# Vector-engine group-norm statistics split into a per-slot part and an aggregation part, with the per-slot part interleaved into the two residual-update loops

A Trainium2 kernel in raw Bass, reviewed for correctness before it was run.

## The reference

~~~python
import numpy as np
import jax
import jax.numpy as jnp
def _softmax(x, axis=-1):
    return jax.nn.softmax(x, axis=axis)
def _gelu(x):
    return jax.nn.gelu(x, approximate=True)
def _silu(x):
    return jax.nn.silu(x)
def _sigmoid(x):
    return jax.nn.sigmoid(x)
def _layernorm(x, axis=-1, eps=1e-05):
    m = jnp.mean(x, axis=axis, keepdims=True)
    v = jnp.var(x, axis=axis, keepdims=True)
    return (x - m) / jnp.sqrt(v + eps)
def _scatter_add(tgt, idx, src, axis=0):
    return tgt.at[idx].add(src)
def _segment_sum(src, seg, n):
    return jax.ops.segment_sum(src, seg, n)
kernel_name = 'mk_conv_preact_d4_conv_nhwc128_r2_4ae4ec'
def setup_inputs(seed: int=0):
    np.random.seed(seed)
    _w = jnp.asarray
    def _rec_inputs():
        import jax
        import jax.numpy as jnp
        _gk = jax.random.key(seed)
        x = -0.000125 + 0.9999 * jax.random.normal(jax.random.fold_in(_gk, 1), (32, 32, 32, 64), jnp.float32)
        return x
    x = _rec_inputs()
    def _L0_conv_setup():
        import jax, jax.numpy as jnp
        import numpy as np
        BN_EPS = 1e-05
        key = jax.random.key(seed)
        k1, k2, k3 = jax.random.split(key, 3)
        B, IN, NEST, P2, OUT = (32, 32, 32, 64, 32)
        ini = float(np.sqrt(3.0 / OUT / IN))
        A = jax.random.normal(k1, (B, IN, NEST, P2), dtype=jnp.float32)
        P1 = jax.random.uniform(k2, (NEST, OUT, IN), dtype=jnp.float32, minval=-ini, maxval=ini)
        P3 = jax.random.uniform(k3, (NEST, OUT, IN), dtype=jnp.float32, minval=-ini, maxval=ini)
        gamma = jnp.ones((OUT,), dtype=jnp.float32)
        beta = jnp.zeros((OUT,), dtype=jnp.float32)
        return {'A': A, 'P1': P1, 'P3': P3, 'gamma': gamma, 'beta': beta, 'permutation_size1': NEST, 'permutation_size2': P2, 'BATCH_SIZE': B}
    _L0_conv_all = _L0_conv_setup()
    _L0_conv_in = {k: v for k, v in _L0_conv_all.items() if k in ('P1', 'P3', 'gamma', 'beta')}
    del _L0_conv_all
    def _L1_conv_setup():
        import jax, jax.numpy as jnp
        import numpy as np
        H = 64
        def dense(x, W, b):
            return jax.nn.silu(x @ W + b)
        def mlp2(x, Ws, bs):
            h = dense(x, Ws[0], bs[0])
            return dense(h, Ws[1], bs[1])
        def residual(x, Ws, bs):
            return x + mlp2(x, Ws, bs)
        key = jax.random.key(seed)
        ks = jax.random.split(key, 7)
        B, N = (4, 128)
        scale = 1.0 / np.sqrt(H)
        kemb = jax.random.normal(ks[0], (B, N, N, H), dtype=jnp.float32)
        emb_W = jax.random.normal(ks[1], (3, 2, H, H), dtype=jnp.float32) * scale
        emb_b = jnp.zeros((3, 2, H), dtype=jnp.float32)
        mult_W = jax.random.normal(ks[2], (2, 2, H, H), dtype=jnp.float32) * scale
        mult_b = jnp.zeros((2, 2, H), dtype=jnp.float32)
        out_W = jax.random.normal(ks[3], (2, H, H), dtype=jnp.float32) * scale
        out_b = jnp.zeros((2, H), dtype=jnp.float32)
        return {'kemb': kemb, 'emb_W': emb_W, 'emb_b': emb_b, 'mult_W': mult_W, 'mult_b': mult_b, 'out_W': out_W, 'out_b': out_b}
    _L1_conv_all = _L1_conv_setup()
    _L1_conv_in = {k: v for k, v in _L1_conv_all.items() if k in ('emb_W', 'emb_b', 'mult_W', 'mult_b', 'out_W', 'out_b')}
    del _L1_conv_all
    def _L2_conv_setup():
        import jax
        import jax.numpy as jnp
        import numpy as np
        from jax import lax
        B, L, A, C = (32, 64, 32, 64)
        KT = 3
        key = jax.random.key(seed)
        k1, k2, k3 = jax.random.split(key, 3)
        x = jax.random.normal(k1, (B, L, A, C), dtype=jnp.float32)
        W = jax.random.normal(k2, (C, C, KT, 1), dtype=jnp.float32) * (1.0 / np.sqrt(C * KT))
        b = jax.random.normal(k3, (C,), dtype=jnp.float32) * 0.01
        return {'x': x, 'W': W, 'b': b}
    _L2_conv_all = _L2_conv_setup()
    _L2_conv_in = {k: v for k, v in _L2_conv_all.items() if k in ('W', 'b')}
    del _L2_conv_all
    def _L3_conv_setup():
        import jax, jax.numpy as jnp
        import numpy as np
        B, H, W, C = (16, 48, 48, 64)
        FOCAL_LEVEL = 3
        FOCAL_WINDOW = 3
        FOCAL_FACTOR = 2
        LN_EPS = 0.001
        def dwconv_same(x, k):
            return jax.lax.conv_general_dilated(x, k, window_strides=(1, 1), padding='SAME', dimension_numbers=('NHWC', 'HWIO', 'NHWC'), feature_group_count=x.shape[-1])
        key = jax.random.key(seed)
        ks = jax.random.split(key, 12)
        s = 0.02
        out_f = 2 * C + (FOCAL_LEVEL + 1)
        inp = {'x': jax.random.normal(ks[0], (B, H, W, C), dtype=jnp.float32), 'Wf': jax.random.normal(ks[1], (C, out_f), dtype=jnp.float32) * s, 'bf': jnp.zeros((out_f,), dtype=jnp.float32), 'Wh': jax.random.normal(ks[2], (C, C), dtype=jnp.float32) * s, 'bh': jnp.zeros((C,), dtype=jnp.float32), 'gamma': jnp.ones((C,), dtype=jnp.float32), 'beta': jnp.zeros((C,), dtype=jnp.float32), 'Wp': jax.random.normal(ks[3], (C, C), dtype=jnp.float32) * s, 'bp': jnp.zeros((C,), dtype=jnp.float32)}
        for l in range(FOCAL_LEVEL):
            kk = FOCAL_FACTOR * l + FOCAL_WINDOW
            inp[f'k{l}'] = jax.random.normal(ks[4 + l], (kk, kk, 1, C), dtype=jnp.float32) * s
        return inp
    _L3_conv_all = _L3_conv_setup()
    _L3_conv_in = {k: v for k, v in _L3_conv_all.items() if k in ('Wf', 'bf', 'k0', 'k1', 'k2', 'Wh', 'bh', 'gamma', 'beta', 'Wp', 'bp')}
    del _L3_conv_all
    return {'x': x, 'L0_conv_P1': _L0_conv_in['P1'], 'L0_conv_P3': _L0_conv_in['P3'], 'L0_conv_gamma': _L0_conv_in['gamma'], 'L0_conv_beta': _L0_conv_in['beta'], 'L1_conv_emb_W': _L1_conv_in['emb_W'], 'L1_conv_emb_b': _L1_conv_in['emb_b'], 'L1_conv_mult_W': _L1_conv_in['mult_W'], 'L1_conv_mult_b': _L1_conv_in['mult_b'], 'L1_conv_out_W': _L1_conv_in['out_W'], 'L1_conv_out_b': _L1_conv_in['out_b'], 'L2_conv_W': _L2_conv_in['W'], 'L2_conv_b': _L2_conv_in['b'], 'L3_conv_Wf': _L3_conv_in['Wf'], 'L3_conv_bf': _L3_conv_in['bf'], 'L3_conv_k0': _L3_conv_in['k0'], 'L3_conv_k1': _L3_conv_in['k1'], 'L3_conv_k2': _L3_conv_in['k2'], 'L3_conv_Wh': _L3_conv_in['Wh'], 'L3_conv_bh': _L3_conv_in['bh'], 'L3_conv_gamma': _L3_conv_in['gamma'], 'L3_conv_beta': _L3_conv_in['beta'], 'L3_conv_Wp': _L3_conv_in['Wp'], 'L3_conv_bp': _L3_conv_in['bp']}
def reference(x, L0_conv_P1, L0_conv_P3, L0_conv_gamma, L0_conv_beta, L1_conv_emb_W, L1_conv_emb_b, L1_conv_mult_W, L1_conv_mult_b, L1_conv_out_W, L1_conv_out_b, L2_conv_W, L2_conv_b, L3_conv_Wf, L3_conv_bf, L3_conv_k0, L3_conv_k1, L3_conv_k2, L3_conv_Wh, L3_conv_bh, L3_conv_gamma, L3_conv_beta, L3_conv_Wp, L3_conv_bp):
    import jax
    import jax.numpy as jnp
    def _L0_conv_ref(A, P1, P3, gamma, beta, permutation_size1, permutation_size2, BATCH_SIZE):
        import jax, jax.numpy as jnp
        import numpy as np
        BN_EPS = 1e-05
        A1 = jnp.einsum('noi,bint->bont', P1, A)
        A3 = jnp.einsum('noi,bin->bon', P3, A.mean(-1))
        x = A1 + 0.1 * A3[..., None]
        x = jax.nn.relu(x)
        mean = x.mean(axis=(0, 2, 3), keepdims=True)
        var = x.var(axis=(0, 2, 3), keepdims=True)
        xn = (x - mean) * jax.lax.rsqrt(var + BN_EPS)
        return xn * gamma[None, :, None, None] + beta[None, :, None, None]
    def _L1_conv_ref(kemb, emb_W, emb_b, mult_W, mult_b, out_W, out_b):
        import jax, jax.numpy as jnp
        import numpy as np
        H = 64
        def dense(x, W, b):
            return jax.nn.silu(x @ W + b)
        def mlp2(x, Ws, bs):
            h = dense(x, Ws[0], bs[0])
            return dense(h, Ws[1], bs[1])
        def residual(x, Ws, bs):
            return x + mlp2(x, Ws, bs)
        self_message = mlp2(kemb, emb_W[0], emb_b[0])
        kemb_0 = mlp2(kemb, emb_W[1], emb_b[1])
        kemb_1 = mlp2(kemb, emb_W[2], emb_b[2])
        kemb_multed = jnp.einsum('bikh,bkjh->bijh', kemb_0, kemb_1)
        kemb_multed = residual(kemb_multed, mult_W[0], mult_b[0])
        kemb_multed = residual(kemb_multed, mult_W[1], mult_b[1])
        return residual(self_message * kemb_multed, out_W, out_b)
    def _L2_conv_ref(x, W, b):
        import jax
        import jax.numpy as jnp
        import numpy as np
        from jax import lax
        B, L, A, C = (32, 64, 32, 64)
        KT = 3
        length, n_agents = (x.shape[1], x.shape[2])
        xc = jnp.transpose(x, (0, 3, 1, 2))
        res = xc
        pad_t = (KT - 1) // 2
        y = lax.conv_general_dilated(xc, W, window_strides=(1, 1), padding=[(pad_t, pad_t), (0, 0)], dimension_numbers=('NCHW', 'OIHW', 'NCHW')) + b[None, :, None, None]
        agent_sum = jnp.sum(y, axis=3, keepdims=True)
        time_sum = jnp.sum(y, axis=2, keepdims=True)
        scale = (length + n_agents - 2) ** 0.5
        g = (agent_sum + time_sum - y) / scale
        out = jax.nn.relu(g + res)
        return jnp.transpose(out, (0, 2, 3, 1))
    def _L3_conv_ref(x, Wf, bf, k0, k1, k2, Wh, bh, gamma, beta, Wp, bp):
        import jax, jax.numpy as jnp
        import numpy as np
        B, H, W, C = (16, 48, 48, 64)
        FOCAL_LEVEL = 3
        FOCAL_WINDOW = 3
        FOCAL_FACTOR = 2
        LN_EPS = 0.001
        def dwconv_same(x, k):
            return jax.lax.conv_general_dilated(x, k, window_strides=(1, 1), padding='SAME', dimension_numbers=('NHWC', 'HWIO', 'NHWC'), feature_group_count=x.shape[-1])
        gelu = lambda t: jax.nn.gelu(t, approximate=False)
        y = jnp.einsum('bhwc,cd->bhwd', x, Wf) + bf
        q = y[..., :C]
        ctx = y[..., C:2 * C]
        gates = y[..., 2 * C:]
        ctx_all = jnp.zeros_like(ctx)
        for l, k in enumerate((k0, k1, k2)):
            ctx = gelu(dwconv_same(ctx, k))
            ctx_all = ctx_all + ctx * gates[..., l:l + 1]
        ctx_global = gelu(jnp.mean(ctx, axis=(1, 2), keepdims=True))
        ctx_all = ctx_all + ctx_global * gates[..., FOCAL_LEVEL:]
        modulator = jnp.einsum('bhwc,cd->bhwd', ctx_all, Wh) + bh
        x_out = q * modulator
        mu = jnp.mean(x_out, axis=-1, keepdims=True)
        var = jnp.mean(jnp.square(x_out - mu), axis=-1, keepdims=True)
        x_out = (x_out - mu) * jax.lax.rsqrt(var + LN_EPS) * gamma + beta
        x_out = jnp.einsum('bhwc,cd->bhwd', x_out, Wp) + bp
        return x_out
    def _gn(v, G=32, eps=1e-05):
        B_, H_, W_, C_ = v.shape
        g = v.reshape(B_, H_, W_, G, C_ // G)
        m = jnp.mean(g, axis=(1, 2, 4), keepdims=True)
        s = jnp.var(g, axis=(1, 2, 4), keepdims=True)
        return ((g - m) / jnp.sqrt(s + eps)).reshape(v.shape)
    def _ln_c(v, eps=1e-06):
        m = jnp.mean(v, axis=-1, keepdims=True)
        s = jnp.var(v, axis=-1, keepdims=True)
        return (v - m) / jnp.sqrt(s + eps)
    def _ln_t(v, eps=1e-05):
        m = jnp.mean(v, axis=-1, keepdims=True)
        s = jnp.var(v, axis=-1, keepdims=True)
        return (v - m) / jnp.sqrt(s + eps)
    def _to_tokens(v):
        B_, H_, W_, C_ = v.shape
        return v.reshape(B_, H_ * W_, C_)
    def _from_tokens(t, like):
        return t.reshape(like.shape)
    x = x + _L0_conv_ref(_gn(x), L0_conv_P1, L0_conv_P3, L0_conv_gamma, L0_conv_beta, 32, 64, 32)
    x = x + _L1_conv_ref(_gn(x), L1_conv_emb_W, L1_conv_emb_b, L1_conv_mult_W, L1_conv_mult_b, L1_conv_out_W, L1_conv_out_b)
    x = x + _L2_conv_ref(_gn(x), L2_conv_W, L2_conv_b)
    x = x + _L3_conv_ref(_gn(x), L3_conv_Wf, L3_conv_bf, L3_conv_k0, L3_conv_k1, L3_conv_k2, L3_conv_Wh, L3_conv_bh, L3_conv_gamma, L3_conv_beta, L3_conv_Wp, L3_conv_bp)
    return x
_drawn_inputs = setup_inputs
def setup_inputs(seed=0):
    import zlib
    import numpy as np
    out = dict(_drawn_inputs(seed))
    spreads = {'L0_conv_gamma': (1.0, 0.2),
     'L0_conv_beta': (0.0, 0.1),
     'L1_conv_emb_b': (0.0, 0.1),
     'L1_conv_mult_b': (0.0, 0.314),
     'L1_conv_out_b': (0.0, 0.1),
     'L3_conv_bf': (0.0, 0.406),
     'L3_conv_bh': (0.0, 0.1),
     'L3_conv_gamma': (1.0, 0.6),
     'L3_conv_beta': (0.0, 0.8),
     'L3_conv_bp': (0.0, 0.1)}
    factors = {'L0_conv_P3': 4.898,
     'L3_conv_k0': 8.0,
     'L3_conv_k1': 8.0,
     'L3_conv_k2': 64.0,
     'L3_conv_Wh': 8.0}
    for name, (base, spread) in spreads.items():
        noise = np.random.default_rng([zlib.crc32(name.encode()), seed]).standard_normal(out[name].shape)
        drawn = base * np.exp(spread * noise) if base else spread * noise
        out[name] = jnp.asarray(drawn.astype(out[name].dtype))
    for name, factor in factors.items():
        out[name] = (out[name] * factor).astype(out[name].dtype)
    return out
~~~

## The kernel before

This version passed the check below.

Parts that the change does not touch are left out, as marked.

~~~python
from contextlib import ExitStack
import concourse.bass as bass
from concourse import mybir
P = 128
F32 = mybir.dt.float32
BF16 = mybir.dt.bfloat16
ALU = mybir.AluOpType
ACT = mybir.ActivationFunctionType
AX = mybir.AxisListType
B, H, W, C = 32, 32, 32, 64
BH = 2
NS = B // BH
TOK = H * W
W4 = P // H
WB = W // W4
HALF = 512
EPS_GN = 1e-5
EPS_BN = 1e-5
EPS_LN = 1e-3
XCH = 4
NCH = B // XCH
NB8 = 8
OWN_CH = 1
POOL_X1 = 2
GS = 4
NG = NS // GS
COLS = WB * B
LEVELS = 3
KERNELS = (3, 5, 7)
UCH = 8
RING = 2
NU = C // UCH
NJ = 3 * W4
UH = 2 * H - 1
WIN = H * UCH
BAND = NJ * UH * UCH
QP = 32
SUB = UCH * COLS // 1024
NSTEP = LEVELS * NU
NHS = 2 * NS
PROJ_EARLY = 4
PROJ_BEFORE = 8
STAGES = 5
PEELED = 6
# ... lines 45 to 54 left out
def conv_steps(engine, step):
    per = [16 * len(band_parts(l)) for l in range(LEVELS)]
    in_pair = sum(per)
    loads = [0, 0]
    def known(l, cu, n, ready, prev):
        loads[n % 2] += per[l]
        step(l, cu, n, loads[n % 2], n % 2, ready, prev)
    known(0, 0, 0, None, None)
    known(1, 0, 1, 0, None)
# ... lines 64 to 88 left out
def conv_preact_kernel(nc, x, P1, P3, bn_gamma, bn_beta, emb_W, emb_b, mult_W, mult_b, out_W, out_b,
                       cW, cb, Wf, bf, k0, k1, k2, Wh, bh_, ln_gamma, ln_beta, Wp, bp, out):
    band_dram = nc.dram_tensor("band_tables", (LEVELS, NU, W4, BAND), F32, kind="Internal")
    ctx = ExitStack()
    with ctx:
        def sb(name, shape, dt=F32):
            return ctx.enter_context(nc.sbuf_tensor(name, shape, dt))
        named = {}
        def sem(name):
            if name not in named:
                named[name] = ctx.enter_context(nc.semaphore(name))
            return named[name]
        XB = sb("XB", [P, NS * TOK])
        WK = sb("WK", [P, 24 * TOK])
        RG = sb("RG", [P, RING, NJ * WIN])
        WT = sb("WT", [P, 19, P])
        WCG = sb("WCG", [P, P + 8])
        ROWB = sb("ROWB", [P, 2 * P + P + 8], BF16)
# ... lines 107 to 112 left out
        BC = sb("BC", [P, 24])
        st = sb("st", [P, GS, 12])
        mv = sb("mv", [P, GS, 2])
        me = sb("me", [P, 2, GS])
        gm = sb("gm", [P, 4, GS])
        TMP = sb("TMP", [P, HALF])
        me4 = sb("me4", [P, 2, NS])
        gm4 = sb("gm4", [P, 4, NS])
        sd = sb("sd", [P, 2, 8])
# ... lines 122 to 129 left out
        ps = ctx.enter_context(nc.psum_tensor("ps", [P, 8, HALF], F32))
# ... lines 131 to 133 left out
        WE, WM, WO, WC, WQ, WHI, CEN, WPI = 0, 6, 10, 12, 15, 16, 17, 18
        GFL = gates[:, :, :].rearrange("p l n -> p (l n)")
        SUMS = [ps[:, i, 0:B // 2] for i in range(2)]
        XA = XB[:, :].rearrange("p (b k c) -> p b k c", b=B, k=WB)
        AF = WK[:, 0:B * WB * C]
        AV = AF.rearrange("p (s k g c) -> p g s k c", g=BH, s=NS, k=WB)
        def A(b0, n, k=slice(0, WB)):
            return AV[:, b0 // NS, b0 % NS:b0 % NS + n, k, :]
        SWB = WK[:, 16384:18432]
        SWQ = WK[:, 22528:24576]
        RSTDE = SWB
        SQ = [WK[:, 18432 + 2048 * i:20480 + 2048 * i] for i in range(2)]
        MEANE = WK[:, 22528:24576]
        RGF = RG[:, :, :].rearrange("p r n -> p (r n)")
        P1N, P3N, P1T, P3T = (RGF[:, 1024 * i:1024 * (i + 1)].rearrange("p (k m) -> p k m", k=WB) for i in range(4))
        CWN = RGF[:, 4096:4096 + 3 * P].rearrange("p (t m) -> p t m", t=3)
        CWR = RGF[:, 4480:4480 + 3 * C]
        SUMA = RGF[:, 4672:4672 + B * WB].rearrange("p (b k) -> p b k", b=B)
        BAND_SB = WK[:, 0:2 * BAND].rearrange("p (l n) -> p l n", l=2)
        TAPS = (0, 9, 34, 83)
        KT = WK[:, 12096:12096 + TAPS[LEVELS] * UCH]
        ROWF = TMP[:, 0:392]
        ROWR = GFL[:, 0:392]
        meanm = GFL[:, 784:784 + P]
        ROWH = GFL[:, 392:784].bitcast(BF16).rearrange("p (a n) -> p a n", a=2)
# ... lines 159 to 162 left out
        G = RGF[:, 0:4096].rearrange("p (s n) -> p s n", s=GS)
        E1, HA, HBF, SELF, K0T, K1T = (buf(i) for i in range(6))
        M, T1, Z = K0T, HBF, K1T
        HBR = HBF.rearrange("p s n -> p (s n)").rearrange("p (h s w) -> p h s w", h=H, s=GS)
        HA0 = K1T
        HBR0 = E1.rearrange("p s n -> p (s n)").rearrange("p (h s w) -> p h s w", h=H, s=GS)
        HAR = HA.rearrange("p s n -> p (s n)").rearrange("p (w s h) -> p w s h", w=W, s=GS)
        XBS = XB[:, :].rearrange("p (s n) -> p s n", s=NS)
        CTX = WK[:, 0:16384]
        G4 = K1T
        CT = [WK[:, 16384 + 2048 * l:18432 + 2048 * l] for l in range(LEVELS)]
        RSUM = WK[:, 22528:24576]
        GLOB = CT[0]
        def ctxv(b, c=C):
            return b.rearrange("p (g c n) -> p g c n", g=BH, c=c)
        MBT, QT, XO, SQT, XR, OT = ([WK[:, 18432 + 1024 * i + HALF * j:18432 + 1024 * i + HALF * (j + 1)] for j in range(2)]
                                    for i in range(6))
        def xcy(hh):
            return ps[:, 4 + 2 * hh:6 + 2 * hh, :].rearrange("p a n -> p (a n)").rearrange("p (t i m) -> p t i m", t=4, i=2)
        AS, TG, G4B = ([RGF[:, 1024 * i + HALF * j:1024 * i + HALF * (j + 1)] for j in range(2)] for i in range(3))
        block = ctx.enter_context(nc.Block())
        @block.sync
        def _(sp):
# ... lines 186 to 222 left out
            load_weights("row_loaded", lambda bh, p: (
                (ROWF[:, at:at + src.shape[0]], bass.AP(tensor=src.tensor, offset=src.offset, ap=[[0, P], [1, src.shape[0]]]))
                for at, src in ((C * bh, emb_b[1, 1]), (P + C * bh, emb_b[2, 1]), (2 * P + C * bh, bf[C:2 * C]),
                                (3 * P + 4 * bh, bf[2 * C:2 * C + 4]))))
# ... lines 227 to 239 left out
            sp.wait_ge(sem("band_stored"), 16 * (LEVELS - 1) * W4)
            sp.wait_ge(sem("x3_ready"), NS)
            def load_bands(l, cu, n):
                slot = n % RING
                if n >= RING:
                    sp.wait_ge(sem("conv_mm"), SUB * n - SUB * (RING - 1))
                for j, w0, w1 in band_parts(l):
                    src = bass.AP(tensor=band_dram.ap().tensor,
                                  offset=((l * NU + cu) * W4 + w0) * BAND + (j * UH + H - 1) * UCH,
                                  ap=[[BAND, w1 - w0], [-UCH, H], [1, WIN]])
# ... lines 250 to 254 left out
            def store(item):
                if item(4):
                    s, hh, low = item(4)
                    sp.wait_ge(sem("ot_ready"), 2 * s + hh + 1)
                    for bh in range(BH):
                        dst = out.rearrange("(g s) h (a q t) c -> g s a h q (t c)", g=BH, a=2, q=W4)
                        sp.dma_start(dst[bh, bass.ds(s, 1), hh, :, :, :].rearrange("o h q n -> (o h) q n"),
                                     OT[hh][:, 256 * bh:256 * (bh + 1)]).then_inc(sem(f"stored{hh}"), 16)
            half_slots(sp, store)
# ... lines 264 to 266 left out
        def _(pool):
# ... lines 268 to 329 left out
            def global_context(item):
                if item(0):
                    s, hh, low = item(0)
                    t = TG[hh].rearrange("p (k g c) -> p k g c", k=4, g=BH)
                    one = bass.ds(s, 1)
                    g_b = gl[:, :, :, one].rearrange("p g c o -> p o g c").to_broadcast([P, 4, BH, C])
                    t_b = gt[:, 4 * hh:4 * hh + 4, :, one].to_broadcast([P, 4, BH, C])
# ... lines 337 to 346 left out
        def _(act):
            for l, (kk, k) in enumerate(zip(KERNELS, (k0, k1, k2))):
                for w in range(W4):
                    src = bass.AP(tensor=k.tensor, offset=k.offset + (kk * kk - 1) * C,
                                  ap=[[UCH, NU], [-C, kk * kk], [1, UCH]])
                    act.dma_start(KT[QP * w:QP * w + NU, UCH * TAPS[l]:UCH * TAPS[l + 1]].rearrange("p (t c) -> p t c", c=UCH),
# ... lines 353 to 384 left out
            def to_channels(slots):
                for s in slots:
                    act.wait_ge(sem("xt_mm"), s + 1)
                    act.wait_ge(sem("x1_ready"), X1_D[min(2 * s + 1, NS - 1)])
                    act.wait_ge(sem("x1_pool"), X1_P[min(2 * s + 1, NS - 1)])
                    nc.scalar.activation(XBS[:, s, :].rearrange("p (h a k) -> p k a h", h=H, a=W4),
                                         unit(s % 4).rearrange("p (k a h) -> p k a h", k=WB, a=W4),
                                         ACT.Copy).then_inc(sem("xt_out_a"), 1)
# ... lines 393 to 405 left out
            def embed_silu(g):
                silu("s1", g, slot(HA), EB + 0)
                silu("k1", g, lambda u: HBR[:, :, u, :], EB + 2, src=lambda v: v.rearrange("p (h w) -> p h w", h=H),
                     free=("x2_ready", "all", GS * (g - 1)))
                silu("s2", g, slot(SELF), EB + 1)
                silu("l1", g, lambda u: HAR[:, :, u, :], EB + 4, src=lambda v: v.rearrange("p (h w) -> p w h", h=H))
# ... lines 412 to 428 left out
            def project_out(s0, s1):
                if s0 == 0:
                    act.wait_ge(sem("x2_ready"), GS * NG)
                for n in range(2 * s0, 2 * s1):
                    s, k = n // 2, 4 * (n % 2)
# ... lines 434 to 452 left out
            products_silu(NG - 1, False)
            def gelu(l, cu, n, loads, odd, ready, prev):
                for j in range(SUB):
                    act.wait_ge(sem("conv_mm"), SUB * n + j + 1)
# ... lines 457 to 468 left out
            def tail(item):
# ... lines 470 to 483 left out
                if item(3):
                    s, hh, low = item(3)
                    if low >= 2:
                        act.wait_ge(sem("xres_mm"), 2 * s + hh - 1)
                    xg = XBS[:, bass.ds(s, 1), :].rearrange("p o (h a w) -> p (o h) a w", h=H, a=2)[:, :, hh, :]
                    nc.scalar.activation(XR[hh].rearrange("p (h w) -> p h w", h=H), xg, ACT.Identity,
                                         bias=BC[:, PB2:PB2 + 1]).then_inc(sem("xr_ready"), 1)
# ... lines 491 to 500 left out
            half_slots(act, tail)
        @block.vector
        def _(dve):
            count = [0]
            def link(ins):
                count[0] += 1
                ins.then_inc(sem("dve_chain"), 1)
                dve.wait_ge(sem("dve_chain"), count[0])
            def take_wait(column):
                nc.vector.memset(small[:, column:column + 1], 0.0)
            TS, TT, STT = nc.vector.tensor_scalar, nc.vector.tensor_tensor, nc.vector.scalar_tensor_tensor
            cp = nc.vector.tensor_copy
            nc.vector.memset(ones[:, :], 1.0).then_inc(sem("ones_set"), 1)
            nc.vector.memset(onesb[:, :], 1.0).then_inc(sem("ones_set"), 1)
            nc.vector.memset(BC[:, 22:23], EPS_LN).then_inc(sem("eps_set"), 1)
            link(nc.vector.memset(meanm[:, :], 0.0))
            link(nc.vector.memset(meanm[0:C, 0:C], 1.0 / C))
            nc.vector.memset(meanm[C:P, C:P], 1.0 / C).then_inc(sem("dve_chain"), 1)
            count[0] += 1
            dve.wait_ge(sem("ident_set"), 1)
            dve.wait_ge(sem("dve_chain"), count[0])
            TT(WT[:, CEN, :], ident[:, :], meanm[:, :], ALU.subtract).then_inc(sem("mats_set"), 1)
            link(nc.vector.tensor_reduce(xh[:, 0, 0:2, :].rearrange("p a b -> p (a b)"),
                                         ident[:, :].rearrange("p (g j) -> p g j", j=2), AX.X, ALU.add))
            TS(pairm[:, :].rearrange("p (g j) -> p g j", j=2),
               xh[:, 0, 0:2, :].rearrange("p a (b o) -> p (a b) o", o=1).to_broadcast([P, 64, 2]), 0.5, None, ALU.mult
               ).then_inc(sem("mats_set"), 1)
            link(nc.vector.tensor_reduce(xh[:, 1, 0, :], ident[:, :].rearrange("p (a h) -> p h a", a=W4), AX.X, ALU.add))
            cp(rowm[:, :].rearrange("p (a h) -> p a h", a=W4), xh[:, 1, 0:1, :].to_broadcast([P, W4, H])
               ).then_inc(sem("mats_set"), 1)
            swb = SWB.rearrange("p (b c) -> p b c", b=B)
            for ch in range(NCH):
                dve.wait_ge(sem(f"x_loaded{ch}"), 16 * W4)
                nc.vector.tensor_reduce(swb[:, XCH * ch:XCH * (ch + 1), :],
                                        XA[:, XCH * ch:XCH * (ch + 1), :, :].rearrange("p b k c -> p b c k"),
                                        AX.X, ALU.add).then_inc(sem("swb_ready"), 1)
                dve.wait_ge(sem("sq_ready"), ch + 1)
                nc.vector.tensor_reduce(SWQ[:, XCH * C * ch:XCH * C * (ch + 1)].rearrange("p (b c) -> p b c", b=XCH),
                                        SQ[ch % 2].rearrange("p (b k c) -> p b c k", b=XCH, k=WB),
                                        AX.X, ALU.add).then_inc(sem("sq_used"), 1)
# ... lines 541 to 559 left out
            for ch in range(NCH):
# ... lines 561 to 570 left out
                link(TT(a, a, r_b, ALU.mult))
                nc.vector.tensor_reduce(SUMA[:, b, :], a, AX.X, ALU.add).then_inc(sem("a_ready"), 1)
            dve.wait_ge(sem("row_loaded"), 16 * 8)
            link(nc.vector.memset(ROWB[:, :], 0.0))
            link(TS(ROWR, ROWF, 1.0 / 32, None, ALU.mult))
            link(cp(ROWB[0:32, :], ROWR[0:32, :]))
            link(cp(ROWH[:, 0, :], ROWR))
            link(TT(ROWR, ROWR, ROWH[:, 0, :], ALU.subtract))
            link(cp(ROWB[32:64, :], ROWR[32:64, :]))
            link(cp(ROWH[:, 1, :], ROWR))
            link(TT(ROWR, ROWR, ROWH[:, 1, :], ALU.subtract))
            cp(ROWB[64:96, :], ROWR[64:96, :]).then_inc(sem("rowb_set"), 1)
            dve.wait_ge(sem("early_loaded"), 16 * 6 * BH)
            for bh in range(BH):
                p = slice(C * bh, C * (bh + 1))
                cp(CWN[p, :, p], CWR[p, :].rearrange("p (i t) -> p t i", t=3)).then_inc(sem("cwn_ready"), 1)
            dve.wait_ge(sem("bn_loaded"), 16 * 2 * W4)
            dve.wait_ge(sem("relu_sq"), 16)
            link(nc.vector.tensor_reduce(small[:, 0:2], xs[:, 0:2, 0:16], AX.X, ALU.add))
            nc.vector.tensor_copy(small[:, 8:10], small[:, 0:2]).then_inc(sem("bnsum_ready"), 1)
            dve.wait_ge(sem("bn_mm"), 1)
            nbn = B * W * C
            link(TS(small[:, 0:2], ps[:, 0, 0:2], 1.0 / nbn, None, ALU.mult))
            link(TT(small[:, 2:3], small[:, 0:1], small[:, 0:1], ALU.mult))
            link(TT(small[:, 3:4], small[:, 1:2], small[:, 2:3], ALU.subtract))
            TS(small[:, 3:4], small[:, 3:4], 0.0, EPS_BN, ALU.max, ALU.add).then_inc(sem("bnvar_ready"), 1)
            dve.wait_ge(sem("bnrstd"), 1)
            link(TT(small[:, 5:6], small[:, 4:5], BC[:, BG:BG + 1], ALU.mult))
            link(TT(small[:, 7:8], small[:, 5:6], small[:, 0:1], ALU.mult))
            TT(small[:, 6:7], BC[:, BB:BB + 1], small[:, 7:8], ALU.subtract).then_inc(sem("bn_coef"), 1)
            scale = (H + W - 2) ** 0.5
            dve.wait_ge(sem("pt2_mm"), 1)
            TS(WT[:, WC:WC + 3, :].rearrange("p t m -> p (t m)"), ps[:, 6, 0:3 * P], 1.0 / scale, None, ALU.mult
               ).then_inc(sem("bc_ready"), 1)
            TS(BC[:, CB63:CB63 + 1], BC[:, CB:CB + 1], (H + W - 1) / scale, None, ALU.mult).then_inc(sem("bc_ready"), 1)
            dve.wait_ge(sem("pb_mm"), 1)
            TT(BC[:, PB2:PB2 + 1], ps[:, 7, 0:1], BC[:, PB:PB + 1], ALU.add).then_inc(sem("bc_ready"), 1)
            TS(WT[:, WPI, :], WT[:, WPI, :], BC[:, LG:LG + 1], None, ALU.mult).then_inc(sem("bc_ready"), 1)
            dve.wait_ge(sem("wpc_mm"), 1)
            cp(WT[:, WPI, :], ps[:, 5, 0:P]).then_inc(sem("bc_ready"), 1)
            def residual1(slots):
                for i in slots:
                    if i % 4 == POOL_X1:
                        continue
                    dve.wait_ge(sem("bn_applied"), i + 1)
                    v = AF[:, 1024 * i:1024 * (i + 1)].rearrange("p (k g c) -> p k g c", k=WB, g=BH)
                    TT(v, v, XA.rearrange("p (g s) k c -> p s k g c", g=BH)[:, i], ALU.add).then_inc(sem("x1_ready"), 1)
            def to_channels(slots):
                for s in slots:
                    dve.wait_ge(sem("xt_mm"), s + 1)
                    dve.wait_ge(sem("x1_ready"), X1_D[min(2 * s + 1, NS - 1)])
                    dve.wait_ge(sem("x1_pool"), X1_P[min(2 * s + 1, NS - 1)])
                    cp(XBS[:, s, :].rearrange("p (h a k) -> p k a h", h=H, a=W4),
                       unit(s % 4).rearrange("p (k a h) -> p k a h", k=WB, a=W4)).then_inc(sem("xt_out_d"), 1)
            residual1(range(0, NS // 2))
            to_channels((0, 2))
            dve.wait_ge(sem("xt_out_a"), 2)
            dve.wait_ge(sem("xt_out_d"), 2)
            def chain(name, base):
                n = [0]
                def lk(ins):
                    n[0] += 1
                    ins.then_inc(sem(name), 1)
                    dve.wait_ge(sem(name), base + n[0])
                return lk, n
            def norm_stats(first, lk, stat_count, to, ready):
                take_wait(30)
                for s in range(GS):
                    for j in range(2):
                        nc.vector.bn_stats(st[:, s, 6 * j:6 * j + 6],
                                           XBS[:, bass.ds(first + s, 1), HALF * j:HALF * (j + 1)].rearrange("p o n -> p (o n)")
                                           ).then_inc(sem("bn_stats"), 1)
                dve.wait_ge(sem("bn_stats"), stat_count)
                take_wait(31)
                for s in range(GS):
                    ins = nc.vector.bn_aggr(mv[:, s, :], st[:, s, :])
                lk(ins)
                lk(cp(to[:, 0, :], mv[:, :, 0]))
                lk(TT(to[:, 1, :], to[:, 0, :], to[:, 0, :], ALU.mult))
                TT(to[:, 1, :], to[:, 1, :], mv[:, :, 1], ALU.add).then_inc(sem(ready), 1)
            def norm_factors(lk, averages, gmv, var):
                lk(cp(gmv[:, 0:2, :], averages))
                lk(TT(gmv[:, 2, :], gmv[:, 0, :], gmv[:, 0, :], ALU.mult))
                lk(TT(gmv[:, 1, :], gmv[:, 1, :], gmv[:, 2, :], ALU.subtract))
                TS(gmv[:, 2, :], gmv[:, 1, :], 0.0, EPS_GN, ALU.max, ALU.add).then_inc(sem(var), 1)
            def averages(bank, n):
                return ps[:, bank, 0:2 * n].rearrange("p (a s) -> p a s", a=2)
            def norm_apply(first, n, dst, ready):
                dve.wait_ge(sem("gnrstd"), n)
                for s in range(GS):
                    TS(dst(s), XBS[:, bass.ds(first + s, 1), :].rearrange("p o n -> p (o n)"), gm[:, 0, s:s + 1],
                       gm[:, 3, s:s + 1], ALU.subtract, ALU.mult).then_inc(sem(ready), 1)
            def norm4_apply(s0, s1):
                for s in range(s0, s1):
                    if s >= GS:
                        dve.wait_ge(sem("proj_mm"), 2 * (s - GS) + 2)
                    TS(G4[:, s % GS, :].rearrange("p (k q h) -> p h k q", k=WB, h=H),
                       XBS[:, s, :].rearrange("p (h k q) -> p h k q", h=H, k=WB), gm4[:, 0, s:s + 1],
                       gm4[:, 3, s:s + 1], ALU.subtract, ALU.mult).then_inc(sem("g4_ready"), 1)
            def slots(b):
                return lambda s: b[:, s, :]
            def layers(g, lk, more, stat_count):
                first = g * GS
                nth = 2 * g + 2 if more else 2 * NG - 1
                if more:
                    norm_stats(first + GS, lk, stat_count + 2 * GS, me[:, :, :], "stats_ready")
                for u in range(GS):
                    dve.wait_ge(sem("ein_mm"), GS * g + u + 1)
                    e1 = E1.rearrange("p s n -> p (s n)").rearrange("p (j q) -> p q j", j=W)
                    cp(e1[:, 32 * u:32 * (u + 1), :], unit(u).rearrange("p (q j) -> p q j", j=W)
                       ).then_inc(sem("ein_out"), 1)
                if more:
                    dve.wait_ge(sem("coef_mm"), nth)
                    norm_factors(lk, averages(7, GS), gm[:, :, :], "gnvar")
                else:
                    dve.wait_ge(sem("coef4_mm"), 1)
                    norm_factors(lk, averages(7, NS - GS), gm4[:, :, 0:NS - GS], "gnvar4")
                for u in range(GS):
                    dve.wait_ge(sem("tr_mm"), GS * g + u + 1)
                    m = M.rearrange("p s (i j) -> p j s i", i=H)
                    cp(m[:, 8 * u:8 * (u + 1), :, :], unit(u).rearrange("p (j s i) -> p j s i", j=8, s=GS)
                       ).then_inc(sem("tr_out"), 1)
                if more:
                    norm_apply(first + GS, nth, slots(G), "g_ready")
                else:
                    dve.wait_ge(sem("gnrstd4"), 1)
                    norm4_apply(0, PROJ_EARLY)
                for u in range(GS):
                    dve.wait_ge(sem("m0b_out"), GS * g + u + 1)
                    TT(M[:, u, :], M[:, u, :], T1[:, u, :], ALU.add).then_inc(sem("res0"), 1)
                for u in range(GS):
                    dve.wait_ge(sem("m1b_out"), GS * g + u + 1)
                    dve.wait_ge(sem("res0"), GS * g + u + 1)
                    TT(M[:, u, :], M[:, u, :], T1[:, u, :], ALU.add).then_inc(sem("res1"), 1)
                    dve.wait_ge(sem("res1"), GS * g + u + 1)
                    TT(M[:, u, :], M[:, u, :], SELF[:, u, :], ALU.mult).then_inc(sem("z1_ready"), 1)
                for u in range(GS):
                    xg = XBS[:, bass.ds(first + u, 1), :].rearrange("p o n -> p (o n)")
                    dve.wait_ge(sem("ob_out"), GS * g + u + 1)
                    lk(TT(M[:, u, :], M[:, u, :], T1[:, u, :], ALU.add))
                    TT(xg, xg, M[:, u, :], ALU.add).then_inc(sem("x2_ready"), 1)
                dve.wait_ge(sem("x2_ready"), GS * g + GS)
                nth = 2 * g + 3 if more else 2 * NG
                stat_count = stat_count + (4 * GS if more else 2 * GS)
                G3, z3 = (E1, Z) if more else (G, M)
                norm_stats(first, lk, stat_count, me[:, :, :], "stats_ready")
                if not more:
                    norm4_apply(4, 6)
                dve.wait_ge(sem("coef_mm"), nth)
                norm_factors(lk, averages(0, GS), gm[:, :, :], "gnvar")
                norm_apply(first, nth, slots(G3), "g3_ready")
                if not more:
                    norm4_apply(6, 8)
                dve.wait_ge(sem("g3_ready"), GS * g + GS)
                g4 = G3.rearrange("p s (h w) -> p s h w", h=H)
                for u in range(GS):
                    nc.vector.tensor_reduce(xh[:, 1, u, :], g4[:, u].rearrange("p h w -> p w h"), AX.X, ALU.add)
                    ins = nc.vector.tensor_reduce(xs[:, u, :], g4[:, u], AX.X, ALU.add)
                lk(ins)
                TT(xh[:, 0], xh[:, 1], g4[:, :, H - 1, :], ALU.subtract).then_inc(sem("xh_ready"), 1)
                TT(xh[:, 2], xh[:, 1], g4[:, :, 0, :], ALU.subtract).then_inc(sem("xh_ready"), 1)
                if not more:
                    norm4_apply(8, PROJ_BEFORE)
                for u in range(GS):
                    TT(z3[:, u, :].rearrange("p (h w) -> p h w", h=H),
                       xs[:, u, :].rearrange("p (h o) -> p h o", o=1).to_broadcast([P, H, W]), g4[:, u], ALU.subtract
                       ).then_inc(sem("z_ready"), 1)
                dve.wait_ge(sem("t_out"), g + 1)
                dve.wait_ge(sem("xh_ready"), 2 * g + 2)
                dve.wait_ge(sem("z_ready"), GS * g + GS)
                for u in range(GS):
                    ins = TT(g4[:, u], g4[:, u], tt[:, u:u + 1, :].to_broadcast([P, H, W]), ALU.add)
                lk(ins)
                if not more:
                    norm4_apply(PROJ_BEFORE, NS - GS)
                for u in range(GS):
                    dve.wait_ge(sem("y_mm"), GS * g + u + 1)
                    TT(G3[:, u, :], unit(u), G3[:, u, :], ALU.add).then_inc(sem("y_out"), 1)
                dve.wait_ge(sem("y_out"), GS * g + 2 * GS)
                for u in range(GS):
                    xg = XBS[:, bass.ds(first + u, 1), :].rearrange("p o n -> p (o n)")
                    STT(out=xg, in0=G3[:, u, :], scalar=0.0, in1=xg, op0=ALU.max, op1=ALU.add).then_inc(sem("x3_ready"), 1)
                dve.wait_ge(sem("x3_ready"), GS * g + GS)
                norm_stats(first, lk, stat_count + 2 * GS, me4[:, :, bass.ds(first, GS)], "stats4_ready")
            lk, _ = chain("chain_first", 0)
            norm_stats(0, lk, 2 * GS, me[:, :, :], "stats_ready")
            dve.wait_ge(sem("coef_mm"), 1)
            norm_factors(lk, averages(0, GS), gm[:, :, :], "gnvar")
            norm_apply(0, 1, slots(G), "g_ready")
            residual1(range(NS // 2, NS))
            to_channels(range(4, NS, 2))
            dve.wait_ge(sem("xt_out_a"), NS // 2)
            dve.wait_ge(sem("xt_out_d"), NS // 2)
            dve.wait_ge(sem("l1_out"), GS)
            nc.vector.memset(small[:, 29:30], 0.0).then_inc(sem("y_out"), GS)
            CHAIN_B = 21
            with dve.Fori(0, NG - 1) as g:
                lk, n = chain("chain_b", g * CHAIN_B)
                layers(g, lk, True, 2 * GS + g * 6 * GS)
                assert n[0] == CHAIN_B, n[0]
            lk, n = chain("chain_b", (NG - 1) * CHAIN_B)
            layers(NG - 1, lk, False, 2 * GS + (NG - 1) * 6 * GS)
            dve.wait_ge(sem("coef4_mm"), 2)
            norm_factors(lk, averages(0, GS), gm4[:, :, NS - GS:NS], "gnvar4")
            dve.wait_ge(sem("gnrstd4"), 2)
            norm4_apply(NS - GS, NS)
            dve.wait_ge(sem("proj_out"), 2 * NS)
            def gate_and_add(l, cu, n, loads, odd, ready, prev):
                dve.wait_ge(sem("conv_out"), SUB * n + SUB)
                if not (isinstance(n, int) and n == 0):
                    dve.wait_ge(sem("gated"), n)
                v = ctxv(CT[l], UCH)
                a = CTX.rearrange("p (g u c n) -> p u g c n", g=BH, u=NU, c=UCH)[:, bass.ds(cu, 1)
                                                                                  ].rearrange("p o g c n -> p (o g) c n")
                gate = gates[:, l, :].rearrange("p (g o n) -> p g o n", g=BH, o=1)
                if l == 0:
                    TT(a, v, gate.to_broadcast([P, BH, UCH, COLS // BH]), ALU.mult).then_inc(sem("gated"), 1)
                elif l == 1:
                    for g in range(BH):
                        for j in range(2):
                            c = slice(4 * j, 4 * (j + 1))
                            t = TMP[:, :].rearrange("p (c n) -> p c n", c=4)
                            piece = 2 * g + j
                            if piece > 0:
                                dve.wait_ge(sem("tmp_added"), 3 * cu + piece)
                            TT(t, v[:, g, c, :], gate[:, g].to_broadcast([P, 4, COLS // BH]), ALU.mult
                               ).then_inc(sem("tmp_ready"), 1)
                            dve.wait_ge(sem("tmp_ready"), 4 * cu + (piece + 1))
                            TT(a[:, g, c, :], a[:, g, c, :], t, ALU.add
                               ).then_inc(sem("tmp_added" if piece < 3 else "gated"), 1)
                else:
                    for g in range(BH):
                        r = RSUM.rearrange("p (g u c s) -> p g u c s", g=BH, u=NU, c=UCH)[:, g, bass.ds(cu, 1)]
                        nc.vector.tensor_reduce(r.rearrange("p o c s -> p (o c) s"),
                                                v[:, g].rearrange("p c (k s) -> p c s k", s=NS), AX.X, ALU.add
                                                ).then_inc(sem("rsum_ready"), 1)
                    dve.wait_ge(sem("rsum_ready"), BH * cu + BH)
                    TT(v, v, gate.to_broadcast([P, BH, UCH, COLS // BH]), ALU.mult).then_inc(sem("ct2_gated"), 1)
                    dve.wait_ge(sem("ct2_gated"), cu + 1)
                    TT(a, a, v, ALU.add).then_inc(sem("gated"), 1)
            conv_steps(dve, gate_and_add)
            dve.wait_ge(sem("glob_out"), 2)
            def tail(item):
# ... lines 814 to 821 left out
                if item(4):
                    s, hh, low = item(4)
                    dve.wait_ge(sem("sd_ready"), 2 * s + hh + 1)
                    nc.vector.reciprocal(rs[:, hh, :], sd[:, hh, :]).then_inc(sem("rs_ready"), 1)
                    dve.wait_ge(sem("rs_ready"), 2 * s + hh + 1)
                    if low >= 2:
# ... lines 828 to 836 left out
                if item(0):
                    s, hh, low = item(0)
                    if low >= 2:
                        dve.wait_ge(sem("q_mm"), 2 * s + hh - 1)
                    one = bass.ds(s, 1)
                    xg = XBS[:, one, :].rearrange("p o (h a w) -> p (o h) a w", h=H, a=2)[:, :, hh, :]
                    TS(G4B[hh].rearrange("p (h w) -> p h w", h=H), xg, gm4[:, 0, one], gm4[:, 3, one],
                       ALU.subtract, ALU.mult).then_inc(sem("g4b_ready"), 1)
                if item(3):
                    s, hh, low = item(3)
                    dve.wait_ge(sem("sqt_ready"), 2 * s + hh + 1)
                    if low >= 1:
                        dve.wait_ge(sem("sd_ready"), 2 * s + hh)
                    nc.vector.tensor_reduce(vr[:, :], SQT[0].rearrange("p (n c) -> p n c", c=C), AX.X, ALU.add
                                            ).then_inc(sem("var_ready"), 1)
            half_slots(dve, tail)
        @block.tensor
        def _(pe):
# ... lines 855 to 874 left out
            for i in range(2):
                for j in range(2):
# ... lines 877 to 879 left out
                    for n in range(2):
                        last = mm(ps[:, (4, 0)[i] + 2 * j + n, :], ones[:, :],
                                  SQ[i][:, 1024 * j + HALF * n:1024 * j + HALF * (n + 1)])
                    last.then_inc(sem("spread_mm"), 1)
            pe.wait_ge(sem("meane_ready"), 2)
# ... lines 885 to 926 left out
            def coef(n, bank=0):
                pe.wait_ge(sem("stats_ready"), n)
                v = ps[:, bank, 0:2 * GS].rearrange("p (a s) -> p a s", a=2)
                mm(v, pairm[:, :], me[:, :, :]).then_inc(sem("coef_mm"), 1)
            def dense(stage, g, w, src, waits):
                for u in range(GS):
                    for name, all_slots, *back in waits:
                        pe.wait_ge(sem(name), GS * (g - 1 if back else g) + (GS if all_slots else u + 1))
                    for j in range(2):
                        last = mm(ps[:, 2 * u + j, :], WT[:, w, :], src[:, u, HALF * j:HALF * (j + 1)])
                    last.then_inc(sem(stage + "_mm"), 1)
            def dense_t(stage, g, w, row, src, waits):
# ... lines 939 to 956 left out
            def products(g):
                dense_t("l2", g, WE + 5, P, lambda i: HAR[:, i].rearrange("p s h -> p (s h)"),
                        [("y_out", False), ("l1_out", True)])
                k0 = K0T.rearrange("p s n -> p (s n)").rearrange("p (i q) -> p i q", i=H)
                k1 = K1T.rearrange("p s n -> p (s n)").rearrange("p (j q) -> p j q", j=W)
# ... lines 962 to 1019 left out
            def coef4(s0, s1, bank):
                pe.wait_ge(sem("stats4_ready"), s1 // GS)
                v = ps[:, bank, 0:2 * (s1 - s0)].rearrange("p (a s) -> p a s", a=2)
                mm(v, pairm[:, :], me4[:, :, s0:s1]).then_inc(sem("coef4_mm"), 1)
            def project(s0, s1):
                g4 = G4.rearrange("p s (k n) -> p s k n", k=WB)
                for n in range(2 * s0, 2 * s1):
# ... lines 1027 to 1030 left out
                    elif 2 * PROJ_BEFORE <= n < 2 * PROJ_BEFORE + 4:
                        pe.wait_ge(sem("y_out"), GS * NG + n - 2 * PROJ_BEFORE + 1)
                    else:
                        pe.wait_ge(sem("proj_out"), n - 3)
# ... lines 1035 to 1079 left out
            pe.wait_ge(sem("proj_out"), 2 * NS)
            def conv(l, cu, n, loads, odd, ready, prev):
                slot = odd
                v = ctxv(CTX if l == 0 else CT[l - 1], C if l == 0 else UCH)
                if l >= 1:
                    pe.wait_ge(sem("conv_out"), SUB * ready + SUB)
                pe.wait_ge(sem(f"ring_loaded{slot}"), loads)
                band = RG[:, slot, :].rearrange("p (j m c) -> p j m c", j=NJ // W4, c=UCH)
                for j in range(SUB):
                    if not (isinstance(n, int) and n < 2):
                        pe.wait_ge(sem("conv_out"), SUB * n + (j - 3))
                    for c in range(UCH // SUB * j, UCH // SUB * (j + 1)):
                        o = ps[:, 4 * slot + c // 2, COLS * (c % 2):COLS * (c % 2 + 1)].rearrange("p (g n) -> p g n", g=BH)
                        if l == 0:
                            x = v.rearrange("p g (u c) n -> p g u c n", u=NU)[:, :, bass.ds(cu, 1), c, :
                                                                               ].rearrange("p g o n -> p g (o n)")
                        else:
# ... lines 1097 to 1104 left out
            for j in range(4):
                last = mm(ps[:, j, :], ones[:, :], RSUM[:, HALF * j:HALF * (j + 1)])
            last.then_inc(sem("glob_mm"), 1)
            pe.wait_ge(sem("glob_out"), 2)
# ... lines 1109 to 1146 left out
_INS = ['x', 'L0_conv_P1', 'L0_conv_P3', 'L0_conv_gamma', 'L0_conv_beta', 'L1_conv_emb_W', 'L1_conv_emb_b',
# ... lines 1148 to 1150 left out
_OUTS = [((32, 32, 32, 64), 'float32')]
def kernel(**inputs):
# ... lines 1153 to 1158 left out
    for name in _INS:
        a = _np.ascontiguousarray(inputs[name])
        arrays[f"in_{name}_dram"] = a
        args.append(nc.dram_tensor(f"in_{name}_dram", a.shape, _mybir.dt.from_np(a.dtype), kind="ExternalInput").ap())
    for i, (shape, dtype) in enumerate(_OUTS):
        dt = _mybir.dt.from_np(_np.dtype(dtype))
        args.append(nc.dram_tensor(f"out_{i}_dram", shape, dt, kind="ExternalOutput").ap())
# ... lines 1166 to 1169 left out
~~~

## The change

The statistics that follow the layer-1 and layer-2 residual updates used to begin only after all four slots of a group had been updated. The change splits `norm_stats` into `slot_stats`, which issues the two `bn_stats` of one slot, and `aggregate`, which does the rest. Each update loop now computes a slot's statistics as soon as that slot is written, so the Vector engine works while it would otherwise wait for `ob_out` or `y_mm` of the next slot. `norm_stats` stays as a wrapper for the places where all four slots are ready at once.

~~~diff
--- before.py
+++ after.py
@@ -632,15 +632,19 @@
                     n[0] += 1
                     ins.then_inc(sem(name), 1)
                     dve.wait_ge(sem(name), base + n[0])
                 return lk, n
+            def slot_stats(first, s):
+                take_wait(30)
+                for j in range(2):
+                    nc.vector.bn_stats(st[:, s, 6 * j:6 * j + 6],
+                                       XBS[:, bass.ds(first + s, 1), HALF * j:HALF * (j + 1)].rearrange("p o n -> p (o n)")
+                                       ).then_inc(sem("bn_stats"), 1)
             def norm_stats(first, lk, stat_count, to, ready):
-                take_wait(30)
                 for s in range(GS):
-                    for j in range(2):
-                        nc.vector.bn_stats(st[:, s, 6 * j:6 * j + 6],
-                                           XBS[:, bass.ds(first + s, 1), HALF * j:HALF * (j + 1)].rearrange("p o n -> p (o n)")
-                                           ).then_inc(sem("bn_stats"), 1)
+                    slot_stats(first, s)
+                aggregate(lk, stat_count, to, ready)
+            def aggregate(lk, stat_count, to, ready):
                 dve.wait_ge(sem("bn_stats"), stat_count)
                 take_wait(31)
                 for s in range(GS):
                     ins = nc.vector.bn_aggr(mv[:, s, :], st[:, s, :])
@@ -708,13 +712,14 @@
                     xg = XBS[:, bass.ds(first + u, 1), :].rearrange("p o n -> p (o n)")
                     dve.wait_ge(sem("ob_out"), GS * g + u + 1)
                     lk(TT(M[:, u, :], M[:, u, :], T1[:, u, :], ALU.add))
                     TT(xg, xg, M[:, u, :], ALU.add).then_inc(sem("x2_ready"), 1)
-                dve.wait_ge(sem("x2_ready"), GS * g + GS)
+                    dve.wait_ge(sem("x2_ready"), GS * g + u + 1)
+                    slot_stats(first, u)
                 nth = 2 * g + 3 if more else 2 * NG
                 stat_count = stat_count + (4 * GS if more else 2 * GS)
                 G3, z3 = (E1, Z) if more else (G, M)
-                norm_stats(first, lk, stat_count, me[:, :, :], "stats_ready")
+                aggregate(lk, stat_count, me[:, :, :], "stats_ready")
                 if not more:
                     norm4_apply(4, 6)
                 dve.wait_ge(sem("coef_mm"), nth)
                 norm_factors(lk, averages(0, GS), gm[:, :, :], "gnvar")
@@ -745,14 +750,14 @@
                     norm4_apply(PROJ_BEFORE, NS - GS)
                 for u in range(GS):
                     dve.wait_ge(sem("y_mm"), GS * g + u + 1)
                     TT(G3[:, u, :], unit(u), G3[:, u, :], ALU.add).then_inc(sem("y_out"), 1)
-                dve.wait_ge(sem("y_out"), GS * g + 2 * GS)
-                for u in range(GS):
+                    dve.wait_ge(sem("y_out"), GS * g + GS + u + 1)
                     xg = XBS[:, bass.ds(first + u, 1), :].rearrange("p o n -> p (o n)")
                     STT(out=xg, in0=G3[:, u, :], scalar=0.0, in1=xg, op0=ALU.max, op1=ALU.add).then_inc(sem("x3_ready"), 1)
-                dve.wait_ge(sem("x3_ready"), GS * g + GS)
-                norm_stats(first, lk, stat_count + 2 * GS, me4[:, :, bass.ds(first, GS)], "stats4_ready")
+                    dve.wait_ge(sem("x3_ready"), GS * g + u + 1)
+                    slot_stats(first, u)
+                aggregate(lk, stat_count + 2 * GS, me4[:, :, bass.ds(first, GS)], "stats4_ready")
             lk, _ = chain("chain_first", 0)
             norm_stats(0, lk, 2 * GS, me[:, :, :], "stats_ready")
             dve.wait_ge(sem("coef_mm"), 1)
             norm_factors(lk, averages(0, GS), gm[:, :, :], "gnvar")
~~~

## The check

The check is the build for the chip, then a run in the instruction-level simulator with its race detector on. The run must end, and the outputs must be finite and agree with the reference within bounds. The ways it can end:

A. it passes
B. a data race: two accesses to the same memory (SBUF, PSUM or DRAM) that nothing orders, a PSUM bank conflict among them
C. a semaphore race: a wait that different increments can meet, or an increment or clear that is not ordered with a wait and can change what the wait sees
D. deadlock or hang: instructions wait on each other for ever, whether the build finds the cycle, the simulator stops, or the run times out
E. NaN or inf turns up in an output or on the way
F. wrong values: finite, but they differ from the reference by more than the check allows
G. a read of memory that was never written or still holds another tile's data, or an access out of bounds
H. the build refuses the kernel: no space, an operand or instruction that the hardware rules do not allow, or a check of the builder such as low-precision accumulation
I. the chip stops the program with an error

## The review, before the run

**Semaphore counts.** `bn_stats` still rises by 2 per slot. One full trip of `layers` adds 8 at the top, 8 after x2 and 8 after x3, which is 24 = `6 * GS`. The waits at `stat_count + 2 * GS`, `+ 4 * GS` and `+ 6 * GS` still match. In the last trip, without the first set, they are `+ 2 * GS` and `+ 4 * GS`.

`lk` calls per trip: three aggregates give 9, two `norm_factors` give 6, the `ob_out` loop gives 4, and the `xs` and `g4` steps give 1 each. The total is 21, equal to `CHAIN_B`.

`x2_ready` and `x3_ready` at `GS * g + u + 1` each count only the Vector engine's own in-order increments. `y_out` starts at 4 from the `small[:, 29:30]` memset, so `GS * g + GS + u + 1` is slot u's own increment.

**XBS.** `slot_stats(first, u)` reads a slot just written by `TT(xg, ...)` or `STT(out=xg, ...)`. The new per-slot waits order each read. `STT` on slot u may now run before `y_mm` of slot u+1. No visible matmul in this phase reads XBS, so no new conflict with PE appears.

**st and mv.** The earlier `bn_aggr` reads of `st` are closed by `lk(ins)` on the last of the four, and completion is in order. New `bn_stats` writes come after that. `mv` is rewritten only after the `bn_stats` wait, which also covers the last `TT` that read it. Both are safe.

**PSUM.** The reads of `unit(u)` and the `y_out` release are unchanged. No bank changes owner.

**Deadlock.** The wait for all four slots is replaced by waits on the engine's own earlier increments. No producer of `ob_out` or `y_mm` is seen to need the later statistics first. Nothing visible closes a cycle.

**Numerics, shapes and the build.** The same `bn_stats` and `bn_aggr` operands are used. Every `bn_stats` still follows either a `take_wait` or another `bn_stats`, so no new instruction form appears.

**The `take_wait` scratch column.** This place deserves the least trust. `take_wait(30)` is a real write: `nc.vector.memset(small[:, column:column + 1], 0.0)`. It used to run once per `norm_stats`, and a later wait on `bn_stats` always stood before the next write of column 30. It now sits inside `slot_stats`.

- In the x2 loop, consecutive memsets are separated by the wait in `lk(TT(M...))` of the next slot. That operation was issued after the memset, so its completion covers the memset.
- In the x3 loop, the wait on the engine's own `y_out` does the same.
- In the wrapper, `for s in range(GS): slot_stats(first, s)` issues memset, two `bn_stats`, memset, and so on. There are four writes of `small[:, 30:31]` with no wait anywhere among them. The `bn_stats` increments are awaited only in `aggregate`, after all four.

The wrapper runs in `norm_stats(0, lk, 2 * GS, ...)` before the loop, and again at the top of each `layers` trip with `more`.

Whether this matters depends on whether the detector takes program order on one engine as an ordering. The kernel suggests that it does not. `tmp_added` exists only so that the Vector engine does not overwrite `t` while its own previous add reads it. The `rsum_ready` wait before `TT(v, v, ...)` and the `z_ready` wait before the `g4` update guard the same kind of same-engine hazard. `link(nc.vector.memset(meanm[:, :], 0.0))` orders a plain write after write.

The Trainium skill's page "VectorE: DVE Perf Modes" also says that the drain between Vector operations is not a visibility fence. All four values are zero, so the numbers would be right either way; only the race detector would object. If it lets in-order writes of one engine pass, nothing else here fails.

Chances: A 0.31, B 0.59, C 0.03, D 0.02, E 0.01, F 0.02, G 0.01, H 0.01, I 0.00.

Forecast: B

## The result

The version failed with a data race.

~~~text
RaceCondition: Single-core race (core 0)
WRITE(small) without proper synchronization with prior op WRITE(small) which is DVE instruction #88, but this WRITE is only synchronized with DVE instructions through #87.
Prior Instruction I-1651 : DVE Memset wait:S[xt_out_d]>=2 out=[dt.float32@small_set+30:[[32, 128], [1, 1]]] mode=Const constant=0 
Current Instruction I-1654 : DVE Memset out=[dt.float32@small_set+30:[[32, 128], [1, 1]]] mode=Const constant=0 
~~~

## The repair

A later version passed the same check. Against the failing version:

~~~diff
--- before.py
+++ after.py
@@ -628,19 +628,19 @@
             dve.wait_ge(sem("xt_out_d"), 2)
             def chain(name, base):
                 n = [0]
                 def lk(ins):
                     n[0] += 1
                     ins.then_inc(sem(name), 1)
                     dve.wait_ge(sem(name), base + n[0])
                 return lk, n
             def slot_stats(first, s):
-                take_wait(30)
+                take_wait(20 + s)
                 for j in range(2):
                     nc.vector.bn_stats(st[:, s, 6 * j:6 * j + 6],
                                        XBS[:, bass.ds(first + s, 1), HALF * j:HALF * (j + 1)].rearrange("p o n -> p (o n)")
                                        ).then_inc(sem("bn_stats"), 1)
             def norm_stats(first, lk, stat_count, to, ready):
                 for s in range(GS):
                     slot_stats(first, s)
                 aggregate(lk, stat_count, to, ready)
             def aggregate(lk, stat_count, to, ready):
~~~

## Why

The fault is the placement of `take_wait(30)` in the new `slot_stats`. `take_wait` is an instruction with an output: `nc.vector.memset(small[:, column:column + 1], 0.0)`. Before the change it ran once per `norm_stats`, and the `bn_stats` wait in that same function came before column 30 could be written again. After the change the wrapper loop `for s in range(GS)` calls `slot_stats(first, s)` four times. The same column is therefore written four times, and nothing waits in between. The `bn_stats` increments are first awaited in `aggregate`, after all four slots.

The message gives the place. The prior write, I-1651, carries `wait:S[xt_out_d]>=2`. The code has `dve.wait_ge(sem("xt_out_d"), 2)` before the helper definitions, and the first Vector instruction issued after it is the memset of slot 0 in `norm_stats(0, lk, 2 * GS, ...)`.

Two `bn_stats` follow for slot 0, which fits I-1652 and I-1653. Then comes I-1654, the memset of slot 1. It is printed with no wait, and its output is the same `small_set+30`.

The last Vector instruction whose completion the engine has waited for is the `cp` of slot 2 in `to_channels((0, 2))`, which raises `xt_out_d` to 2. The memset of slot 0 is the next Vector instruction in the code. That fits the message's "through #87" against a prior write that is #88. The detector does not accept the engine's own program order as ordering the two writes.

The repair changes one line: `take_wait(30)` becomes `take_wait(20 + s)`. Slots 0 to 3 now write columns 20 to 23, so the four memsets of one `norm_stats` call no longer share bytes. Each column is next written only after an `aggregate`, whose wait covers every `bn_stats` of the call and with them the memsets issued earlier. In the two residual loops u also runs 0 to 3, and an `aggregate` follows each loop.

The row step of 32 in the message's access pattern puts columns 20 to 23 inside `small`. The printed uses of `small` are columns 0 to 9, 29, 30 and 31. Whether the lines left out use 20 to 23 is not visible, but the later version passed.

This is a cure for the reported pair: the overlapping write is gone, not hidden behind a changed check. It adds no wait, and apart from the scratch column it leaves the split and both interleaved loops as they were, so the early statistics themselves did not have to be undone; what the split did wrong was to carry the memset into the wrapper's loop.

Calling `take_wait(30)` once in `norm_stats`, and separately in the two loops, should also do (not run).

The run stopped at the first race. That the wrapper call at the top of `layers` would race in the same way follows from the code, but no run shows it. Whether the x2 and x3 loops alone would have passed with column 30 is also not run. There a wait on a later Vector instruction, through `lk` or `y_out`, stands before each next memset.

## On a chip

No harm to results is visible: both memsets write 0.0 to the same column, no printed line reads column 30, and either order leaves zero. In this case the checker objects to an ordering whose outcome does not matter. This rests on the printed code only; no chip run is shown.

## The review in hindsight

The review was right in letter and place. The deciding step was to treat `take_wait(30)` as "a real write" and to ask, for each of its three call sites, which wait lies between one write and the next. The two residual loops each had one. The wrapper had "four writes of `small[:, 30:31]` with no wait anywhere among them", and the reported pair is the first two of those.

The open question was whether the detector takes program order on one engine as ordering. The review settled it from existing same-engine waits such as `tmp_added` and `link(nc.vector.memset(meanm[:, :], 0.0))`. Those lines suggest the rule but do not prove it, and the chance of 0.59 reflects that. The message confirmed the rule.

## What to carry to other kernels

When a helper moves from once per call into a loop, list every write it makes, including dummy writes to scratch that exist only to carry a wait, and find what separates one trip's write from the next. Here the detector reported two Vector-engine writes to the same bytes because no semaphore wait that covers the first stood before the second, even though both store the same constant. Check each call site separately: a helper can be safe in loops that contain waits and racy in a wrapper loop that has none. A column per trip removes the overlap within one pass of the loop; check that a wait covering those writes comes before the columns are used again.
